# A change to a kernel

A Trainium2 kernel in raw Bass. Each change is traced through the code before it is run; then its result is given, and at the end why.

## The inputs

From the reference program:

~~~python
kernel_name = 'mk_conv_seq_d2_conv_nchw64_9b43a4'
_drawn_inputs = setup_inputs
def setup_inputs(seed: int = 0):
    np.random.seed(seed)
    _w = jnp.asarray
    def _rec_inputs():
        import jax
        import jax.numpy as jnp
        _gk = jax.random.key(seed)
        x = -0.0005207 + 1.001 * jax.random.normal(jax.random.fold_in(_gk, 1), (8, 64, 64, 64), jnp.float32)
        return x
    x = _rec_inputs()
    def _L0_conv_setup():
        import jax, jax.numpy as jnp
        import numpy as np
        INTER = 32
        def conv1x1(x, w, b):
            return jnp.einsum('bchw,oc->bohw', x, w) + b[None, :, None, None]
        key = jax.random.key(seed)
        ks = jax.random.split(key, 12)
        B, C, H, W = (8, 64, 64, 64)
        inter = INTER
        s_in = 1.0 / np.sqrt(C)
        s_int = 1.0 / np.sqrt(inter)
        return {'x': jax.random.normal(ks[0], (B, C, H, W), jnp.float32), 'g_w': jax.random.normal(ks[1], (inter, C), jnp.float32) * s_in, 'g_b': jax.random.normal(ks[2], (inter,), jnp.float32) * s_in, 'theta_w': jax.random.normal(ks[3], (inter, C), jnp.float32) * s_in, 'theta_b': jax.random.normal(ks[4], (inter,), jnp.float32) * s_in, 'phi_w': jax.random.normal(ks[5], (inter, C), jnp.float32) * s_in, 'phi_b': jax.random.normal(ks[6], (inter,), jnp.float32) * s_in, 'W_w': jax.random.normal(ks[7], (C, inter), jnp.float32) * s_int, 'W_b': jax.random.normal(ks[8], (C,), jnp.float32) * s_int, 'Wz1_w': jax.random.normal(ks[9], (C, inter), jnp.float32) * s_int, 'Wz1_b': jax.random.normal(ks[10], (C,), jnp.float32) * s_int, 'mb': jax.random.normal(ks[11], (inter, 256), jnp.float32)}
    _L0_conv_all = _L0_conv_setup()
    _L0_conv_in = {k: v for k, v in _L0_conv_all.items() if k in ('g_w', 'g_b', 'theta_w', 'theta_b', 'phi_w', 'phi_b', 'W_w', 'W_b', 'Wz1_w', 'Wz1_b', 'mb', )}
    del _L0_conv_all
    def _L1_conv_setup():
        import jax, jax.numpy as jnp
        import numpy as np
        key = jax.random.key(seed)
        k1, k2 = jax.random.split(key)
        B, C, H, W = (8, 64, 64, 64)
        x = jax.random.normal(k1, (B, C, H, W), dtype=jnp.float32)
        stdv = 1.0 / np.sqrt(C)
        weight = jax.random.uniform(k2, (C, C), dtype=jnp.float32, minval=-stdv, maxval=stdv)
        return {'x': x, 'weight': weight}
    _L1_conv_all = _L1_conv_setup()
    _L1_conv_in = {k: v for k, v in _L1_conv_all.items() if k in ('weight', )}
    del _L1_conv_all
    return {
        "x": x,
        "L0_conv_g_w": _L0_conv_in["g_w"],
        "L0_conv_g_b": _L0_conv_in["g_b"],
        "L0_conv_theta_w": _L0_conv_in["theta_w"],
        "L0_conv_theta_b": _L0_conv_in["theta_b"],
        "L0_conv_phi_w": _L0_conv_in["phi_w"],
        "L0_conv_phi_b": _L0_conv_in["phi_b"],
        "L0_conv_W_w": _L0_conv_in["W_w"],
        "L0_conv_W_b": _L0_conv_in["W_b"],
        "L0_conv_Wz1_w": _L0_conv_in["Wz1_w"],
        "L0_conv_Wz1_b": _L0_conv_in["Wz1_b"],
        "L0_conv_mb": _L0_conv_in["mb"],
        "L1_conv_weight": _L1_conv_in["weight"],
    }
def setup_inputs(seed=0):
    import zlib
    import numpy as np
    out = dict(_drawn_inputs(seed))
    spreads = {}
    factors = {'L0_conv_phi_b': 2.844}
    for name, (base, spread) in spreads.items():
        noise = np.random.default_rng([zlib.crc32(name.encode()), seed]).standard_normal(out[name].shape)
        drawn = base * np.exp(spread * noise) if base else spread * noise
        out[name] = jnp.asarray(drawn.astype(out[name].dtype))
    for name, factor in factors.items():
        out[name] = (out[name] * factor).astype(out[name].dtype)
    return out
~~~

## The kernel

This version passes the check below. Parts that the changes do not touch are left out, as marked.

~~~python
from contextlib import ExitStack
import concourse.bass as bass
from concourse import mybir
ALU = mybir.AluOpType
ACT = mybir.ActivationFunctionType
AX_X = mybir.AxisListType.X
F32 = mybir.dt.float32
F16 = mybir.dt.float16
BF16 = mybir.dt.bfloat16
U32 = mybir.dt.uint32
RMAX = bass.bass_isa.ReduceOp.max
P = 128
GROUP = 512
# ... lines 14 to 17 left out
def non_local_then_graph(nc, x, weights_in, wstat_in, bstat_in, out_w_in, out_b_in, g_bias_in,
                         bank_in, bank_t_in, ident_in, out):
    B, C, N = x.shape
    I = C // 2
    NG = N // GROUP
    NK = N // GROUP
    NC = N // P
    PER = GROUP // P
    BANK = bank_in.shape[1]
    BC = BANK // P
    S0 = 3 * I
    R0 = S0 + 2
    R1 = C + 2
    MAIN = [2 * I + 1, C + 1]
    BANKW = I + 1
    ACC = [PER * (MAIN[0] + BANKW), PER * MAIN[1]]
# ... lines 34 to 39 stand in the diff
        return b * NG + g
    def tile0(b, layer, g):
        return group_no(b, g) * T[layer]
    def splits0(who, b, layer, g):
        return group_no(b, g) * SPLITS[layer][who]
# ... lines 45 to 51 left out
    with ExitStack() as ctx:
        def sb(name, shape, dt):
            return ctx.enter_context(nc.sbuf_tensor(name, shape, dt))
        def psum(name, shape, dt):
            return ctx.enter_context(nc.psum_tensor(name, shape, dt))
        def sem(name):
            return ctx.enter_context(nc.semaphore(name))
        def sem_pair(name):
            return [sem(f"{name}_{layer}") for layer in range(2)]
# ... lines 61 to 68 left out
        b_out = sb("b_out", [P, 1], F32)
        g_bias = sb("g_bias", [P, PER * I], F32)
        bank = sb("bank", [P, BANK], F32)
        bank_t = sb("bank_t", [P, BC, I], F32)
        bank_val = sb("bank_val", [P, BC, 2 * I + 1], F16)
# ... lines 74 to 76 left out
        zero16 = sb("zero16", [32, GROUP], F16)
        x_sb = sb("x_sb", [P, N], F32)
        x16 = sb("x16", [P, N], F16)
        full32 = sb("full32", [S0, 2, GROUP], F32)
        q0 = sb("q0", [P, N], F16)
# ... lines 82 to 87 stand in the diff
        x1_full = sb("x1_full", [P, GROUP], F32)
        q1a = sb("q1a", [P, N], F16)
        k1a = sb("k1a", [P, N], F16)
        q1b = sb("q1b", [P, N], F16)
        k1b = sb("k1b", [P, N], F16)
        v1 = sb("v1", [P, NC, 2 * C + 1], F16)
        out_sb = sb("out_sb", [C, N], F32)
        w_exp = [sb(f"w_exp_{n}", [P, PER, GROUP], F32) for n in range(2)]
        w_rest = [sb(f"w_rest_{n}", [P, PER, GROUP], F16) for n in range(2)]
        e_bank = sb("e_bank", [P, BC, GROUP], F32)
        e_bank_rest = sb("e_bank_rest", [P, BC, GROUP], F16)
        bank_max = sb("bank_max", [C + 2, GROUP], F16)
        max_part = [sb(f"max_part_{n}", [P, PER, NK], F32) for n in range(2)]
# ... lines 101 to 103 left out
        recip = [sb(f"recip_{n}", [P, 2 * PER], F32) for n in range(2)]
        y_sum = sb("y_sum", [P, PER * I], F32)
        y_norm = [sb(f"y_norm_{n}", [P, PER, C], F32) for n in range(2)]
        y_t = sb("y_t", [C, GROUP], F32)
# ... lines 108 to 113 stand in the diff
        bound = sb("bound", [P, 6], F32)
        w_clamp = sb("w_clamp", [P, 5], F32)
        pow_up = sb("pow_up", [P, 6], F32)
# ... lines 117 to 145 stand in the diff
        scale_step = sem("scale_step")
        scale0_ready = sem("scale0_ready")
        scale1_ready = sem("scale1_ready")
        x_hi_ready = sem("x_hi_ready")
        x16_ready = sem("x16_ready")
        theta_psum_ready = sem("theta_psum_ready")
        phi_psum_ready = sem("phi_psum_ready")
        v_psum_ready = sem_pair("v_psum_ready")
        theta_ready = sem("theta_ready")
        phi_ready = sem("phi_ready")
# ... lines 156 to 158 left out
        stack0_ready = sem("stack0_ready")
        x1_hi_ready = sem("x1_hi_ready")
        x1_lo_ready = sem("x1_lo_ready")
# ... lines 162 to 176 left out
        y_seen = sem("y_seen")
        yt_psum_ready = sem_pair("yt_psum_ready")
        yt_free = sem_pair("yt_free")
        proj_psum_ready = sem("proj_psum_ready")
        x1_ready = sem("x1_ready")
# ... lines 182 to 190 left out
        exp_upper = [w_exp[n][:, :, :].bitcast(BF16) for n in range(2)]
        bank_upper = e_bank[:, :, :].bitcast(BF16)
        def upper(view, slot, first, count):
            return view[:, slot, 2 * first + 1:2 * (first + count):2]
# ... lines 195 to 224 stand in the diff
            sp.wait_ge(out_stored, (B * NG + 1) * 16)
        @block.tensor
        def _(pe):
            def row_tile(b, layer, g, kt, i):
                pe.wait_ge(row_free[layer], tile0(b, layer, g) + kt * PER + i + 1)
                queries = bass.ds(g * GROUP + i * P, P)
                keys = bass.ds(kt * GROUP, GROUP)
                if layer == 0:
                    mm = pe.matmul(row_ps[:, 0, :], q0[0:S0, queries], k0[0:S0, keys],
# ... lines 234 to 301 left out
            def turn_maxima(live, layer, g):
                images = dict(live)
                if layer == 0 and len(live) == 2:
                    pe.wait_ge(max_rows_ready[1], group_no(images[1], g) + 1)
                pe.wait_ge(max_cols_ready[layer], group_no(images[layer], g) + 1)
# ... lines 307 to 315 left out
            def clear_sums(b, layer, g):
                pe.wait_ge(acc_free[layer], group_no(b, g) + 1)
# ... lines 318 to 331 left out
            def last_steps(live, g, nxt, nxt2):
                kt = NK - 1
                for layer, b, s in last_order(live):
# ... lines 335 to 346 left out
                    elif nxt:
                        if ahead == T[layer]:
                            pe.wait_ge(max_rows_ready[layer], group_no(b, g + 1) + 1)
# ... lines 350 to 356 left out
            def turn_rows(live, layer, g):
# ... lines 358 to 361 left out
                elif layer == 0:
                    pe.wait_ge(yt_free[1], group_no(images[1], g) + 2)
                else:
                    pe.wait_ge(yt_free[0], group_no(images[0], g) + 1)
                pe.wait_ge(y_ready[layer], n + 2)
                pe.sem_inc(y_seen, 1)
# ... lines 368 to 370 left out
            def project_out(b, g):
                pe.wait_ge(yt_free[0], group_no(b, g) + 2)
                pe.wait_ge(x1_ready, group_no(b, g) + 1)
                pe.matmul(proj_ps[:, :], w_out[:, :], y_t[:, :], start=True, stop=True)\
# ... lines 375 to 381 stand in the diff
                        hooks[1][3] = lambda: turn_rows(live, 1, g - 1)
# ... lines 383 to 403 stand in the diff
                    pe.matmul(ps[:, i * w:(i + 1) * w], stack[:, tokens], w16[:, 0, c0:c1],
                              start=True, stop=False)
                    mm = pe.matmul(ps[:, i * w:(i + 1) * w], stack[:, tokens], w16[:, 1, c0:c1],
                                   start=False, stop=True)
                mm.then_inc(v_psum_ready[layer], 1)
# ... lines 409 to 412 left out
            def fill(live):
                images = dict(live)
                def tile(j, rows):
# ... lines 416 to 423 stand in the diff
                        pe.wait_ge(v_ready[1], n + 1)
                        project_values(1, j)
                    if rows:
# ... lines 427 to 439 stand in the diff
                    tile(j, True)
                if 0 in images:
                    pe.wait_ge(stack0_ready, group_no(images[0] + 1, 0) + 1)
                row_tiles(live, 0, NK - 1)
# ... lines 444 to 447 left out
                for layer, b in live:
                    pe.wait_ge(v_ready[layer], group_no(b + 1, 0) + 1)
            def passes(live):
                for layer, b in live:
                    turn_maxima(live, layer, 0)
                for layer, b in live:
                    pe.wait_ge(max_rows_ready[layer], group_no(b, 0) + 1)
# ... lines 455 to 480 left out
        def _(act):
            def exp_tile(b, layer, g, kt, c):
# ... lines 483 to 485 left out
                by = (logit[:, 0:1], scales1[:, LOGIT1])[layer]
                act.activation(w_exp[layer][:, c % PER, :], col_ps[:, layer, :], ACT.Exp,
                               scale=by).then_inc(exp_ready[layer], 1)
            def exp_bank(b, g, c):
# ... lines 490 to 492 left out
                act.activation(e_bank[:, c, :], col_ps[:, 0, :], ACT.Exp,
                               scale=logit[:, 1:2]).then_inc(exp_ready[0], 1)
            def max_rows(b, layer, g):
                act.wait_ge(max_psum_ready[layer], group_no(b, g) + 1)
                cols = bass.ds(g * GROUP, GROUP)
                if layer == 0:
                    act.activation(bank_max[C:C + 2, :], turn_ps[C:C + 2, :], ACT.Copy)
                    act.activation(q0[S0:R0, cols], turn_ps[S0:R0, :], ACT.Copy).then_inc(max_rows_ready[0], 1)
                else:
                    act.activation(q1b[C:R1, cols], turn_ps[C:R1, :], ACT.Copy).then_inc(max_rows_ready[1], 1)
            def take_sums(b, layer, g):
                act.wait_ge(exp_free[layer], tile0(b, layer, g) + T[layer] + PER)
                act.wait_ge(y_ready[layer], group_no(b, g) + 1)
                act.activation(acc_sb[layer][:, 0:ACC[layer]], acc_ps[layer][:, 0:ACC[layer]], ACT.Copy)\
                    .then_inc(acc_free[layer], 1)
            def group(live, g, nxt):
                with act.Fori(0, NK - 1) as kt:
                    for c in range(2, PER + 2):
                        for layer, b in live:
                            exp_tile(b, layer, g, kt, c)
                for layer, b, s in last_order(live):
                    tile = s + 2
                    if nxt and layer == 1 and tile == T[1] - 1:
                        max_rows(b, 1, g + 1)
                    if tile < NC:
                        exp_tile(b, layer, g, NK - 1, tile - NC + PER)
                    elif tile < T[layer]:
                        exp_bank(b, g, tile - NC)
                    elif nxt:
                        exp_tile(b, layer, g + 1, 0, tile - T[layer])
                    if nxt and layer == 0 and tile == T[0] - 1:
                        max_rows(b, 0, g + 1)
                for layer, b in live:
                    take_sums(b, layer, g)
            def passes(live):
# ... lines 528 to 531 left out
                        exp_tile(b, layer, 0, 0, tile)
                with act.Fori(0, NG - 1) as g:
                    group(live, g, True)
# ... lines 535 to 563 stand in the diff
                                act.wait_ge(stack0_ready, n + 1)
                            act.activation(full32[:, i, :], ps[0:S0, :], ACT.Identity,
                                           scale=factor[0:S0, i:i + 1], bias=b_scaled[0:S0, i:i + 1])
                            act.activation(stack[0:S0, cols], ps[0:S0, :], ACT.Identity,
                                           scale=factor[0:S0, i:i + 1], bias=b_scaled[0:S0, i:i + 1])\
                                .then_inc(done, 1)
                    if 1 in images:
# ... lines 571 to 576 stand in the diff
            round_of([(0, 0)])
            with act.Fori(0, B - 1) as b:
                round_of([(1, b), (0, b + 1)])
            round_of([(1, B - 1)])
        @block.gpsimd
        def _(pool):
            def split(b, layer, g, kt, c):
# ... lines 584 to 630 stand in the diff
            round_of([(1, B - 1)])
        @block.vector
        def _(v):
            def powers(peaks, width):
                bits = peaks.bitcast(U32)
# ... lines 636 to 645 stand in the diff
                v.tensor_copy(bound[:, 3:4], peak_all[:, :]).then_inc(scale_step, 1)
                v.wait_ge(scale_step, n + 2)
                v.scalar_tensor_tensor(bound[:, 4:5], bound[:, 2:3], stat_all[:, 4:5], out_const[:, :],
                                       ALU.mult, ALU.add).then_inc(scale_step, 1)
                v.wait_ge(scale_step, n + 3)
                v.tensor_tensor(bound[:, 4:5], bound[:, 4:5], peak_all[:, :], ALU.add).then_inc(scale_step, 1)
                v.wait_ge(scale_step, n + 4)
                v.tensor_tensor(bound[:, 5:6], bound[:, 4:5], stat_all[:, 3:4], ALU.mult).then_inc(scale_step, 1)
                v.wait_ge(scale_step, n + 5)
                v.tensor_scalar(bound[:, :], bound[:, :], TINY, None, ALU.max).then_inc(scale_step, 1)
# ... lines 656 to 661 stand in the diff
                v.tensor_scalar(sc1, pow_up[:, 4:6], 4.0, None, ALU.mult)
                v.tensor_scalar(inv1, pow_dn[:, 4:6], 0.125, None, ALU.mult).then_inc(scale_step, 1)
                v.wait_ge(scale_step, n + 8)
                v.scalar_tensor_tensor(factor[:, :], scale0[:, 0:3], inv0[:, 3:4], w_i[:, 0:3],
                                       ALU.mult, ALU.mult)
# ... lines 667 to 673 stand in the diff
                v.tensor_tensor(scales1_next[:, LOGIT1], inv1[:, 0:1], inv1[:, 0:1], ALU.mult)
                v.scalar_tensor_tensor(lift[:, 0:1], scale0[:, 0:1], LIFT, scale0[:, 1:2],
                                       ALU.mult, ALU.mult).then_inc(scale_step, 1)
                v.scalar_tensor_tensor(lift[:, 1:2], scale0[:, 1:2], LIFT / BANK_SCALE, w_s[:, 4:5],
                                       ALU.mult, ALU.mult)
                v.scalar_tensor_tensor(scales1_next[:, LIFT1], sc1[:, 0:1], LIFT, sc1[:, 0:1],
                                       ALU.mult, ALU.mult).then_inc(scale_step, 1)
                v.wait_ge(scale_step, n + 10)
# ... lines 682 to 696 stand in the diff
                chunks = bass.ds(j * PER, PER)
                dst = (v0, v1)[layer]
                lo = (I, C + 1)[layer]
                v.tensor_copy(dst[:, chunks, 0:w], here).then_inc(v_hi_ready[layer], 1)
                v.wait_ge(v_hi_ready[layer], n + 1)
                v.tensor_tensor(dst[:, chunks, lo:lo + w], here, dst[:, chunks, 0:w], ALU.subtract)\
                    .then_inc(v_ready[layer], 1)
# ... lines 704 to 707 left out
            def bank_row_max(b, g, t):
                v.wait_ge(row_ready[0], tile0(b, 0, g) + NC + t + 1)
                v.tensor_reduce(neg_max[0][:, PER + 2 * t:PER + 2 * t + 2],
                                row_ps[:, 0, :].rearrange("p (i k) -> p i k", k=BANK),
                                AX_X, ALU.max, negate=True).then_inc(row_free[0], 1)
# ... lines 713 to 730 left out
            def split_after(b, layer, g, kt, c):
# ... lines 732 to 734 left out
                v.tensor_tensor(w_rest[layer][:, c + 1, :], w_exp[layer][:, c + 1, :],
                                upper(exp_upper[layer], c + 1, 0, GROUP), ALU.subtract).then_inc(split_v[layer], 1)
# ... lines 737 to 744 left out
            def last_steps(live, g, nxt, nxt2):
                kt = NK - 1
                for layer, b, s in last_order(live):
# ... lines 748 to 756 left out
                    elif s == NC:
                        v.wait_ge(exp_ready[0], tile0(b, 0, g) + NC + 2)
                        v.tensor_tensor(e_bank_rest[:, 1, :], e_bank[:, 1, :], upper(bank_upper, 1, 0, GROUP),
                                        ALU.subtract).then_inc(split_v[0], 1)
            def normalise(b, layer, g):
# ... lines 762 to 765 left out
                by = recip[layer][:, 0:PER].unsqueeze(2)
                if layer:
                    v.reciprocal(recip[1][:, 0:PER], main[:, :, C]).then_inc(norm_step[1], 1)
# ... lines 769 to 776 left out
                v.reciprocal(recip[0][:, PER:], side[:, :, I]).then_inc(norm_step[0], 1)
                v.tensor_tensor(half, main[:, :, 0:I], main[:, :, I:2 * I], ALU.add).then_inc(norm_step[0], 1)
# ... lines 779 to 781 left out
                v.scalar_tensor_tensor(y_norm[0][:, :, I:C], side[:, :, 0:I], w_i[:, 4:5],
                                       recip[0][:, PER:].unsqueeze(2).broadcast_to([P, PER, I]),
                                       ALU.mult, ALU.mult).then_inc(y_ready[0], 1)
            def take_rows(b, layer, g):
                v.wait_ge(yt_psum_ready[layer], group_no(b, g) + 1)
                cols = bass.ds(g * GROUP, GROUP)
                if layer == 0:
                    v.tensor_copy(y_t[:, :], turn_ps[0:C, :]).then_inc(yt_free[0], 1)
# ... lines 790 to 803 stand in the diff
                        hooks[2][0] = lambda: take_rows(images[1], 1, g - 1)
# ... lines 805 to 815 stand in the diff
                with v.Fori(0, NG - 2) as g:
# ... lines 817 to 856 stand in the diff
                        bank_row_max(images[0], 0, t)
                for layer, b in live:
                    group_maxima(b, layer, 0)
# ... lines 860 to 865 left out
            v.memset(k0[S0:R0, :], 1.0).then_inc(consts_set, 1)
            v.memset(k1b[C:R1, :], 1.0).then_inc(consts_set, 1)
            v.memset(v0[:, :, 2 * I:2 * I + 1], 1.0).then_inc(consts_set, 1)
            v.memset(v1[:, :, C:C + 1], 1.0).then_inc(consts_set, 1)
            v.memset(bank_val[:, :, I:I + 1], 1.0).then_inc(consts_set, 1)
            for layer in range(2):
# ... lines 872 to 878 stand in the diff
            v.tensor_tensor(b_out[:, :], b_out2[:, 0:1], b_out2[:, 1:2], ALU.add).then_inc(consts_set, 1)
            v.tensor_reduce(stat[:, 0:6], w_stat[:, :, :], AX_X, ALU.add, apply_absolute_value=True)\
                .then_inc(stats_ready, 1)
            v.tensor_reduce(stat[:, 6:11], b_stat[:, :].unsqueeze(2), AX_X, ALU.max,
                            apply_absolute_value=True).then_inc(stats_ready, 1)
            v.tensor_reduce(stat[:, 11:15], w_stat[:, 0:4, :], AX_X, ALU.max, apply_absolute_value=True)\
                .then_inc(stats_ready, 1)
            v.tensor_reduce(stat[:, 15:16], bank[:, :], AX_X, ALU.max, apply_absolute_value=True)\
# ... lines 887 to 900 left out
            v.tensor_scalar(w_i[:, :], pow_dn[:, 0:5], 0.125, None, ALU.mult).then_inc(setup_step, 1)
# ... lines 902 to 905 left out
            v.tensor_scalar(bank32[:, :], bank[:, :], w_s[:, 4:5], None, ALU.mult).then_inc(setup_step, 1)
            v.wait_ge(setup_step, 7)
            v.tensor_copy(w16[:, 0, :], w_scaled[:, :])
            v.tensor_copy(bank_val[:, :, 0:I], bank_t[:, :, :])
            v.tensor_copy(bank_stack[:, :], bank32[:, :]).then_inc(setup_step, 1)
            v.wait_ge(setup_step, 8)
            v.tensor_tensor(w16[:, 1, :], w_scaled[:, :], w16[:, 0, :], ALU.subtract)
            v.tensor_tensor(bank_val[:, :, I + 1:], bank_t[:, :, :], bank_val[:, :, 0:I],
# ... lines 914 to 919 stand in the diff
            round_of([(1, B - 1)])
def kernel(x, L0_conv_g_w, L0_conv_g_b, L0_conv_theta_w, L0_conv_theta_b, L0_conv_phi_w, L0_conv_phi_b,
           L0_conv_W_w, L0_conv_W_b, L0_conv_Wz1_w, L0_conv_Wz1_b, L0_conv_mb, L1_conv_weight):
# ... lines 923 to 927 left out
    def rows(t):
# ... lines 929 to 936 left out
    arrays = {
# ... lines 938 to 941 left out
        "bstat": np.stack([np.tile(a(t), P // t.shape[0]) for t in (
            L0_conv_theta_b, L0_conv_phi_b, L0_conv_g_b, L0_conv_W_b, L0_conv_Wz1_b)], axis=1),
        "out_w": np.concatenate([np.tile(a(L0_conv_W_w).T, (1, 2)), np.tile(a(L0_conv_Wz1_w).T, (1, 2))], axis=0),
        "out_b": np.stack([np.tile(a(L0_conv_W_b), 2), np.tile(a(L0_conv_Wz1_b), 2)], axis=1),
        "g_bias": np.tile(a(L0_conv_g_b), (P, GROUP // P)),
# ... lines 947 to 958 left out
~~~

## The check

Each version is built for the chip and then run in the instruction-level simulator with its race detector on. The run must end, and the outputs must be finite and agree with the reference within bounds. A version can fail by a data race, a semaphore race, a deadlock, NaN or inf, wrong values, a read of memory that it has not written, or a refusal by the build. The simulator fills memory that was never written with NaN and refuses most reads of bytes that still belong to an earlier tile. The race detector takes semaphore waits and drains, with what follows from them, as order. Queue order serves between TensorE's matmuls and transposes, except in the row-tile case below; on another engine it does not order a compute instruction's write after an earlier compute instruction's read, whatever the distance. It also counts as data races, when nothing orders them, two engines on one PSUM bank and 32-partition quadrant, reads included; two matmuls from different row tiles of one tiling mode into one bank and quadrant; and two Pool instructions in which different Q7 cores both read or both write the same 16 partitions, the cores being counted from each operand's start partition. A wait on an engine's compute instruction covers its earlier compute instructions. Most reads of SBUF or PSUM bytes last written under another tensor's name are refused, padding included.

## Change 1, to the kernel above

~~~diff
--- before.py
+++ after.py
@@ -34,6 +34,7 @@
     T = [NC + BC, NC]
     BANK_SCALE = float(I) ** -0.5
     WCOLS = [(0, S0), (S0, 2 * S0), (2 * S0, 2 * S0 + I), (2 * S0 + I, 2 * S0 + I + C)]
+    HEAD = 5
     assert S0 <= 96 and BC == 2 and PER == 4 and NG == NK and B > 2
     SPLITS = [(NK + 1, 3 * NK + 1), (2 * NK, 2 * NK)]
     def group_no(b, g):
@@ -82,6 +83,7 @@
         k0 = sb("k0", [P, N], F16)
         bank32 = sb("bank32", [P, BANK], F32)
         bank_stack = sb("bank_stack", [P, BANK], F16)
+        x_keep = sb("x_keep", [P, GROUP], F32)
         v0 = sb("v0", [P, NC, 2 * I + 1], F16)
         v32 = [sb("v32_0", [P, PER * I], F32), sb("v32_1", [P, PER * C], F32)]
         x1 = sb("x1", [P, N], F32)
@@ -108,6 +110,7 @@
         NSTAT = 6 + 5 + 4 + 1
         stat = sb("stat", [P, NSTAT], F32)
         stat_all = sb("stat_all", [P, NSTAT], F32)
+        peak_part = sb("peak_part", [P, NG], F32)
         peak = sb("peak", [P, 1], F32)
         peak_all = sb("peak_all", [P, 1], F32)
         out_const = sb("out_const", [P, 1], F32)
@@ -117,29 +120,33 @@
         pow_dn = sb("pow_dn", [P, 6], F32)
         w_s = sb("w_s", [P, 5], F32)
         w_i = sb("w_i", [P, 5], F32)
-        scale0 = sb("scale0", [P, 4], F32)
-        inv0 = sb("inv0", [P, 4], F32)
-        factor = sb("factor", [P, 3], F32)
-        b_scaled = sb("b_scaled", [P, 2], F32)
+        SCALES = 24
+        scales_next = sb("scales_next", [P, SCALES], F32)
+        scales_now = sb("scales_now", [P, SCALES], F32)
+        scales1 = sb("scales1", [P, 7], F32)
         g_bias_scaled = sb("g_bias_scaled", [P, PER * I], F32)
-        logit = sb("logit", [P, 2], F32)
-        lift = sb("lift", [P, 2], F32)
-        scales1_next = sb("scales1_next", [P, 7], F32)
-        scales1 = sb("scales1", [P, 7], F32)
+        def layer0_scales(tile):
+            return [tile[:, a:e] for a, e in ((0, 4), (4, 8), (8, 11), (11, 13), (13, 15), (15, 17))]
+        scale0, inv0, factor, b_scaled, logit, lift = layer0_scales(scales_now)
         SC1, INV1, FACTOR1, LOGIT1, LIFT1 = (slice(0, 2), slice(2, 4), slice(4, 5), slice(5, 6), slice(6, 7))
         row_ps = psum("row_ps", [P, 2, GROUP], F32)
         col_ps = psum("col_ps", [P, 2, GROUP], F32)
         acc_ps = [psum(f"acc_ps_{n}", [P, GROUP], F32) for n in range(2)]
         turn_ps = psum("turn_ps", [P, GROUP], F32)
         proj_ps = psum("proj_ps", [P, GROUP], F32)
+        theta_ps, v0_ps = col_ps[:, 0, :], col_ps[:, 1, :]
         phi_ps, v1_ps = acc_ps
         weights_loaded = sem("weights_loaded")
         x_loaded = sem("x_loaded")
+        x_last_loaded = sem("x_last_loaded")
         out_stored = sem("out_stored")
         consts_set = sem("consts_set")
         stats_ready = sem("stats_ready")
         stats_all_ready = sem("stats_all_ready")
         setup_step = sem("setup_step")
+        peak_part_ready = sem("peak_part_ready")
+        image_kept = sem("image_kept")
+        scales1_set = sem("scales1_set")
         peak_ready = sem("peak_ready")
         peak_seen = sem("peak_seen")
         peak_all_ready = sem("peak_all_ready")
@@ -195,30 +202,37 @@
         block = ctx.enter_context(nc.Block())
         @block.sync
         def _(sp):
-            def load_group(b, g):
+            def load_group(b, g, done):
                 cols = bass.ds(g * GROUP, GROUP)
                 for half in range(2):
                     sp.dma_start(x_sb[half * C:(half + 1) * C, cols],
-                                 x[bass.ds(b, 1), :, cols].rearrange("a c n -> (a c) n")).then_inc(x_loaded, 16)
+                                 x[bass.ds(b, 1), :, cols].rearrange("a c n -> (a c) n")).then_inc(done, 16)
             def store_group(b, g):
                 cols = bass.ds(g * GROUP, GROUP)
                 sp.wait_ge(yt_free[1], group_no(b, g) + 2)
                 sp.dma_start(out[bass.ds(b, 1), :, cols].rearrange("a c n -> (a c) n"),
                              out_sb[:, cols]).then_inc(out_stored, 16)
-            def reload_group(b, g):
-                sp.wait_ge(x1_ready, group_no(b, g) + 2)
-                load_group(b + 1, g)
             sp.sem_inc(out_stored, 16)
-            with sp.Fori(0, NG) as g:
-                load_group(0, g)
+            with sp.Fori(0, NG - 1) as g:
+                load_group(0, g, x_loaded)
+            load_group(0, NG - 1, x_last_loaded)
             for dst, src in WEIGHT_LOADS:
                 sp.dma_start(dst, src).then_inc(weights_loaded, 16)
-            with sp.Fori(0, NG) as g:
-                reload_group(0, g)
+            with sp.Fori(0, NG - 1) as g:
+                sp.wait_ge(x1_ready, group_no(0, g) + 2)
+                load_group(1, g, x_loaded)
+            sp.wait_ge(image_kept, 1)
+            load_group(1, NG - 1, x_last_loaded)
             with sp.Fori(0, B - 2) as b:
-                with sp.Fori(0, NG) as g:
+                with sp.Fori(0, NG - 1) as g:
                     store_group(b, g)
-                    reload_group(b + 1, g)
+                    sp.wait_ge(x1_ready, group_no(b + 1, g) + 2)
+                    load_group(b + 2, g, x_loaded)
+                sp.wait_ge(image_kept, b + 2)
+                load_group(b + 2, NG - 1, x_last_loaded)
+                store_group(b, NG - 1)
+            sp.sem_inc(x_loaded, (NG - 1) * 32)
+            sp.sem_inc(x_last_loaded, 32)
             with sp.Fori(B - 2, B) as b:
                 with sp.Fori(0, NG) as g:
                     store_group(b, g)
@@ -375,7 +389,7 @@
                     .then_inc(proj_psum_ready, 1)
             def head(live, g, nxt, finish):
                 images = dict(live)
-                hooks = {kt: {} for kt in range(4)}
+                hooks = {kt: {} for kt in range(HEAD)}
                 hooks[0]["clear"] = True
                 if finish:
                     if 1 in images:
@@ -383,21 +397,21 @@
                     if 0 in images:
                         hooks[2][1] = lambda: turn_rows(live, 0, g - 1)
                         hooks[3][1] = lambda: project_out(images[0], g - 1)
-                for kt in range(4):
+                for kt in range(HEAD):
                     steps(live, g, kt, nxt, hooks[kt])
             def rest(live, g, nxt, nxt2):
-                with pe.Fori(4, NK - 1) as kt:
+                with pe.Fori(HEAD, NK - 1) as kt:
                     steps(live, g, kt, nxt)
                 last_steps(live, g, nxt, nxt2)
             def project_image(j):
                 cols = bass.ds(j * GROUP, GROUP)
-                for ps, (c0, c1), done in ((proj_ps, WCOLS[0], theta_psum_ready),
+                for ps, (c0, c1), done in ((theta_ps, WCOLS[0], theta_psum_ready),
                                            (phi_ps, WCOLS[1], phi_psum_ready)):
                     pe.matmul(ps[0:S0, :], w16[:, 0, c0:c1], x16[:, cols], start=True, stop=False)
                     pe.matmul(ps[0:S0, :], w16[:, 1, c0:c1], x16[:, cols], start=False, stop=True)\
                         .then_inc(done, 1)
             def project_values(layer, j):
-                stack, ps, (c0, c1) = ((x16, proj_ps, WCOLS[2]), (q1a, v1_ps, WCOLS[3]))[layer]
+                stack, ps, (c0, c1) = ((x16, v0_ps, WCOLS[2]), (q1a, v1_ps, WCOLS[3]))[layer]
                 w = c1 - c0
                 for i in range(PER):
                     tokens = bass.ds(j * GROUP + i * P, P)
@@ -416,8 +430,10 @@
                     if 0 in images:
                         n = group_no(images[0], j)
                         pe.wait_ge(x16_ready, n + 1)
+                        pe.wait_ge(phi_ready, n + 1)
+                        project_image(j)
                         pe.wait_ge(v_ready[0], n + 1)
-                        project_image(j)
+                        project_values(0, j)
                     if 1 in images:
                         n = group_no(images[1], j)
                         pe.wait_ge(x1_lo_ready, n + 2)
@@ -427,13 +443,8 @@
                         if 0 in images:
                             pe.wait_ge(stack0_ready, group_no(images[0], j) + 1)
                         row_tiles(live, 0, j - 1)
-                    if 0 in images:
-                        pe.wait_ge(phi_ready, group_no(images[0], j) + 1)
-                        project_values(0, j)
                 for layer, b in live:
                     pe.wait_ge(acc_free[layer], group_no(b, 0) + 1)
-                if 0 in images:
-                    pe.wait_ge(x1_ready, group_no(images[0], 0) + 1)
                 pe.sem_inc(y_seen, 1)
                 tile(0, False)
                 with pe.Fori(1, NK) as j:
@@ -535,29 +546,29 @@
                 group(live, NG - 1, False)
             def fill(live):
                 images = dict(live)
-                if 1 in images:
-                    act.wait_ge(scale1_ready, images[1] + 1)
-                if 0 in images:
-                    act.wait_ge(scale0_ready, images[0] + 1)
-                with act.Fori(0, NK) as j:
+                def image_hi(j):
+                    cols = bass.ds(j * GROUP, GROUP)
+                    act.activation(x16[:, cols], x_sb[:, cols], ACT.Copy, scale=scale0[:, 3:4])\
+                        .then_inc(x_hi_ready, 1)
+                def x1_hi(j):
+                    cols = bass.ds(j * GROUP, GROUP)
+                    n = group_no(images[1], j)
+                    act.wait_ge(x1_ready, n + 2)
+                    act.wait_ge(x1_lo_ready, n + 1)
+                    by = scales1[:, 0:1]
+                    act.activation(k1a[:, cols], x1[:, cols], ACT.Copy, scale=by)
+                    act.activation(x1_full[:, :], x1[:, cols], ACT.Copy, scale=by)
+                    act.activation(q1a[0:C, cols], x1[0:C, cols], ACT.Copy, scale=by[0:C])
+                    act.activation(q1b[0:C, cols], x1[0:C, cols], ACT.Copy, scale=by[0:C])\
+                        .then_inc(x1_hi_ready, 1)
+                def tile(j, more):
                     cols = bass.ds(j * GROUP, GROUP)
                     if 0 in images:
-                        act.activation(x16[:, cols], x_sb[:, cols], ACT.Copy, scale=scale0[:, 3:4])\
-                            .then_inc(x_hi_ready, 1)
-                    if 1 in images:
-                        n = group_no(images[1], j)
-                        act.wait_ge(x1_ready, n + 2)
-                        act.wait_ge(x1_lo_ready, n + 1)
-                        by = scales1[:, 0:1]
-                        act.activation(k1a[:, cols], x1[:, cols], ACT.Copy, scale=by)
-                        act.activation(x1_full[:, :], x1[:, cols], ACT.Copy, scale=by)
-                        act.activation(q1a[0:C, cols], x1[0:C, cols], ACT.Copy, scale=by[0:C])
-                        act.activation(q1b[0:C, cols], x1[0:C, cols], ACT.Copy, scale=by[0:C])\
-                            .then_inc(x1_hi_ready, 1)
-                    if 0 in images:
+                        if more:
+                            image_hi(j + 1)
                         n = group_no(images[0], j)
                         for i, (ps, stack, come, done) in enumerate(
-                                ((proj_ps, q0, theta_psum_ready, theta_ready),
+                                ((theta_ps, q0, theta_psum_ready, theta_ready),
                                  (phi_ps, k0, phi_psum_ready, phi_ready))):
                             act.wait_ge(come, n + 1)
                             if i == 0:
@@ -571,6 +582,17 @@
                         act.wait_ge(v_psum_ready[1], group_no(images[1], j) + 1)
                         act.activation(v32[1][:, :], v1_ps[:, 0:PER * C], ACT.Copy, scale=scales1[:, FACTOR1])\
                             .then_inc(v32_ready[1], 1)
+                        if more:
+                            x1_hi(j + 1)
+                if 0 in images:
+                    act.wait_ge(scale0_ready, images[0] + 1)
+                    image_hi(0)
+                if 1 in images:
+                    act.wait_ge(scale1_ready, images[1] + 1)
+                    x1_hi(0)
+                with act.Fori(0, NK - 1) as j:
+                    tile(j, True)
+                tile(NK - 1, False)
             def round_of(live):
                 fill(live)
                 passes(live)
@@ -584,47 +606,63 @@
                 pool.wait_ge(exp_ready[layer], tile0(b, layer, g) + kt * PER + c + 1)
                 pool.tensor_tensor(w_rest[layer][:, c, :], w_exp[layer][:, c, :],
                                    upper(exp_upper[layer], c, 0, GROUP), ALU.subtract).then_inc(split_p[layer], 1)
-            def group(live, g):
+            def group(live, g, last=False):
                 images = dict(live)
-                with pool.Fori(0, NK) as kt:
+                def tile(kt):
                     for c in (0, 2):
                         for layer, b in live:
                             split(b, layer, g, kt, c)
                     if 0 in images:
                         split(images[0], 0, g, kt, 3)
+                with pool.Fori(0, NK - 1) as kt:
+                    tile(kt)
+                if last and 0 in images:
+                    peak_over_partitions(images[0] + 1)
+                tile(NK - 1)
                 if 0 in images:
                     pool.wait_ge(exp_ready[0], tile0(images[0], 0, g) + NC + 1)
                     pool.tensor_tensor(e_bank_rest[:, 0, :], e_bank[:, 0, :], upper(bank_upper, 0, 0, GROUP),
                                        ALU.subtract).then_inc(split_p[0], 1)
+            def peak_over_partitions(b):
+                pool.wait_ge(peak_ready, b + 1)
+                pool.sem_inc(peak_seen, 1)
+                pool.partition_all_reduce(peak_all[:, :], peak[:, :], P, RMAX).then_inc(peak_all_ready, 1)
             def round_of(live):
                 images = dict(live)
+                def x1_lo(j, alone):
+                    cols = bass.ds(j * GROUP, GROUP)
+                    if not alone:
+                        pool.wait_ge(stack0_ready, group_no(images[0], j) + 1)
+                    pool.wait_ge(x1_hi_ready, group_no(images[1], j) + 1)
+                    pool.tensor_tensor(k1b[0:C, cols], x1_full[0:C, :], k1a[0:C, cols], ALU.subtract)
+                    pool.tensor_tensor(q1a[C:P, cols], x1_full[C:P, :], k1a[C:P, cols], ALU.subtract)\
+                        .then_inc(x1_lo_ready, 1)
+                def stack0_lo(j):
+                    cols = bass.ds(j * GROUP, GROUP)
+                    n = group_no(images[0], j)
+                    if 1 in images:
+                        pool.wait_ge(x1_lo_ready, group_no(images[1], j) + 2)
+                    pool.wait_ge(theta_ready, n + 1)
+                    pool.tensor_tensor(q0[I:2 * I, cols], full32[I:2 * I, 0, :], q0[I:2 * I, cols],
+                                       ALU.subtract)
+                    pool.wait_ge(phi_ready, n + 2)
+                    pool.tensor_tensor(k0[2 * I:S0, cols], full32[2 * I:S0, 1, :], k0[2 * I:S0, cols],
+                                       ALU.subtract).then_inc(stack0_ready, 1)
+                if 1 in images:
+                    x1_lo(0, True)
+                with pool.Fori(0, NK - 1) as j:
+                    if 0 in images:
+                        stack0_lo(j)
+                    if 1 in images:
+                        x1_lo(j + 1, 0 not in images)
                 if 0 in images:
-                    pool.wait_ge(peak_ready, images[0] + 1)
-                    pool.sem_inc(peak_seen, 1)
-                    pool.partition_all_reduce(peak_all[:, :], peak[:, :], P, RMAX).then_inc(peak_all_ready, 1)
-                with pool.Fori(0, NK) as j:
-                    cols = bass.ds(j * GROUP, GROUP)
-                    if 1 in images:
-                        if 0 in images:
-                            pool.wait_ge(stack0_ready, group_no(images[0], j) + 1)
-                        pool.wait_ge(x1_hi_ready, group_no(images[1], j) + 1)
-                        pool.tensor_tensor(k1b[0:C, cols], x1_full[0:C, :], k1a[0:C, cols], ALU.subtract)
-                        pool.tensor_tensor(q1a[C:P, cols], x1_full[C:P, :], k1a[C:P, cols], ALU.subtract)\
-                            .then_inc(x1_lo_ready, 1)
-                    if 0 in images:
-                        n = group_no(images[0], j)
-                        if 1 in images:
-                            pool.wait_ge(x1_lo_ready, group_no(images[1], j) + 2)
-                        pool.wait_ge(theta_ready, n + 1)
-                        pool.tensor_tensor(q0[I:2 * I, cols], full32[I:2 * I, 0, :], q0[I:2 * I, cols],
-                                           ALU.subtract)
-                        pool.wait_ge(phi_ready, n + 1)
-                        pool.tensor_tensor(k0[2 * I:S0, cols], full32[2 * I:S0, 1, :], k0[2 * I:S0, cols],
-                                           ALU.subtract).then_inc(stack0_ready, 1)
-                with pool.Fori(0, NG) as g:
+                    stack0_lo(NK - 1)
+                with pool.Fori(0, NG - 1) as g:
                     group(live, g)
+                group(live, NG - 1, last=True)
             pool.wait_ge(stats_ready, 8)
             pool.partition_all_reduce(stat_all[:, :], stat[:, :], P, RMAX).then_inc(stats_all_ready, 1)
+            peak_over_partitions(0)
             round_of([(0, 0)])
             with pool.Fori(0, B - 1) as b:
                 round_of([(1, b), (0, b + 1)])
@@ -636,10 +674,16 @@
                 v.tensor_scalar(pow_dn[:, 0:width].bitcast(U32), bits, EXPONENT, None, ALU.bitwise_and)
                 return v.tensor_scalar(pow_up[:, 0:width].bitcast(U32), bits, EXPONENT, EXPONENT,
                                        ALU.bitwise_xor, ALU.bitwise_and)
+            def peak_of_group(g):
+                v.tensor_reduce(peak_part[:, bass.ds(g, 1)], x_sb[:, bass.ds(g * GROUP, GROUP)], AX_X, ALU.max,
+                                apply_absolute_value=True).then_inc(peak_part_ready, 1)
+            def peak_of_next(b, g):
+                v.wait_ge(x_loaded, (b * (NG - 1) + g + 1) * 32)
+                peak_of_group(g)
             def image_scales(b):
                 n = b * 11
-                v.tensor_reduce(peak[:, :], x_sb[:, :], AX_X, ALU.max, apply_absolute_value=True)\
-                    .then_inc(peak_ready, 1)
+                v.wait_ge(peak_part_ready, group_no(b + 1, 0))
+                v.tensor_reduce(peak[:, :], peak_part[:, :], AX_X, ALU.max).then_inc(peak_ready, 1)
                 v.wait_ge(peak_all_ready, b + 1)
                 v.scalar_tensor_tensor(bound[:, 0:3], stat_all[:, 0:3], peak_all[:, 0:1], stat_all[:, 6:9],
                                        ALU.mult, ALU.add).then_inc(scale_step, 1)
@@ -656,6 +700,8 @@
                 v.wait_ge(scale_step, n + 6)
                 powers(bound[:, :], 6).then_inc(scale_step, 1)
                 v.wait_ge(scale_step, n + 7)
+                scale0, inv0, factor, b_scaled, logit, lift = layer0_scales(scales_next)
+                scales1_next = scales_next[:, SCALES - 7:]
                 sc1, inv1 = scales1_next[:, SC1], scales1_next[:, INV1]
                 v.tensor_scalar(scale0[:, :], pow_up[:, 0:4], 4.0, None, ALU.mult)
                 v.tensor_scalar(inv0[:, :], pow_dn[:, 0:4], 0.125, None, ALU.mult)
@@ -667,7 +713,6 @@
                 v.scalar_tensor_tensor(scales1_next[:, FACTOR1], sc1[:, 1:2], inv1[:, 0:1], w_i[:, 3:4],
                                        ALU.mult, ALU.mult)
                 v.tensor_tensor(b_scaled[:, :], b_stat[:, 0:2], scale0[:, 0:2], ALU.mult)
-                v.tensor_scalar(g_bias_scaled[:, :], g_bias[:, :], scale0[:, 2:3], None, ALU.mult)
                 v.tensor_tensor(logit[:, 0:1], inv0[:, 0:1], inv0[:, 1:2], ALU.mult)
                 v.scalar_tensor_tensor(logit[:, 1:2], inv0[:, 1:2], BANK_SCALE, w_i[:, 4:5],
                                        ALU.mult, ALU.mult)
@@ -682,15 +727,20 @@
                 v.tensor_scalar(lift[:, :], lift[:, :], LIFT_MOST, None, ALU.min)
                 v.tensor_scalar(scales1_next[:, LIFT1], scales1_next[:, LIFT1], LIFT_MOST, None, ALU.min)\
                     .then_inc(scale_step, 1)
-                v.wait_ge(scale_step, n + 11)
-                v.memset(recip[0][:, :], 1.0).then_inc(scale0_ready, 1)
+            def take_scales(b):
+                v.wait_ge(scale_step, (b + 1) * 11)
+                v.tensor_copy(scales1[:, :], scales_now[:, SCALES - 7:]).then_inc(scales1_set, 1)
+                v.wait_ge(scales1_set, b + 1)
+                v.tensor_copy(scales_now[:, :], scales_next[:, :]).then_inc(scale0_ready, 1)
+                v.wait_ge(scale0_ready, b + 1)
+                v.tensor_scalar(g_bias_scaled[:, :], g_bias[:, :], scale0[:, 2:3], None, ALU.mult)
             def values(b, layer, j):
                 n = group_no(b, j)
                 w = (I, C)[layer]
                 here = v32[layer][:, :]
                 if layer == 0:
                     v.wait_ge(v_psum_ready[0], n + 1)
-                    v.scalar_tensor_tensor(here, proj_ps[:, 0:PER * w], factor[:, 2:3], g_bias_scaled[:, :],
+                    v.scalar_tensor_tensor(here, v0_ps[:, 0:PER * w], factor[:, 2:3], g_bias_scaled[:, :],
                                            ALU.mult, ALU.add).then_inc(v32_ready[0], 1)
                 v.wait_ge(v32_ready[layer], n + 1)
                 here = here.rearrange("p (i c) -> p i c", c=w)
@@ -790,14 +840,15 @@
                 else:
                     v.tensor_tensor(out_sb[:, cols], turn_ps[0:C, :], x1[0:C, cols], ALU.add)\
                         .then_inc(yt_free[1], 1)
-            def add_image(b, g):
+            def add_image(b, g, last=False):
                 cols = bass.ds(g * GROUP, GROUP)
+                image = x_keep[:, :] if last else x_sb[:, cols]
                 v.wait_ge(proj_psum_ready, group_no(b, g) + 1)
-                v.scalar_tensor_tensor(x1[:, cols], proj_ps[:, :], b_out[:, :], x_sb[:, cols],
+                v.scalar_tensor_tensor(x1[:, cols], proj_ps[:, :], b_out[:, :], image,
                                        ALU.add, ALU.add).then_inc(x1_ready, 1)
             def head(live, g, nxt, finish):
                 images = dict(live)
-                hooks = {kt: {} for kt in range(4)}
+                hooks = {kt: {} for kt in range(HEAD)}
                 if finish:
                     hooks[0][3] = lambda: [normalise(b, layer, g - 1) for layer, b in live]
                     if 1 in images:
@@ -805,11 +856,17 @@
                     if 0 in images:
                         hooks[3][0] = lambda: take_rows(images[0], 0, g - 1)
                         hooks[3][3] = lambda: add_image(images[0], g - 1)
-                for kt in range(4):
+                        hooks[4][3] = lambda: peak_of_next(images[0] + 1, g - 1)
+                for kt in range(HEAD):
                     steps(live, g, kt, nxt, hooks[kt])
             def rest(live, g, nxt, nxt2):
-                with v.Fori(4, NK - 1) as kt:
+                with v.Fori(HEAD, NK - 1) as kt:
                     steps(live, g, kt, nxt)
+                if not nxt and 0 in dict(live):
+                    next_image = dict(live)[0] + 1
+                    v.wait_ge(x_last_loaded, (next_image + 1) * 32)
+                    peak_of_group(NG - 1)
+                    image_scales(next_image)
                 last_steps(live, g, nxt, nxt2)
             def passes(live):
                 head(live, 0, True, False)
@@ -817,40 +874,48 @@
                     rest(live, g, True, True)
                     head(live, g + 1, True, True)
                 rest(live, NG - 2, True, False)
+                images = dict(live)
+                if 0 in images:
+                    v.tensor_copy(x_keep[:, :], x_sb[:, (NG - 1) * GROUP:]).then_inc(image_kept, 1)
                 head(live, NG - 1, False, True)
                 rest(live, NG - 1, False, False)
                 for layer, b in live:
                     normalise(b, layer, NG - 1)
+                if 0 in images:
+                    take_scales(images[0] + 1)
                 for layer, b in live:
                     take_rows(b, layer, NG - 1)
-                    if layer == 0:
-                        add_image(b, NG - 1)
+                if 0 in images:
+                    v.memset(q1b[C:R1, :], 0.0).then_inc(scale1_ready, 1)
+                    add_image(images[0], NG - 1, last=True)
             def row_maxima(live, g, kt):
                 for i in range(PER):
                     for layer, b in live:
                         row_max(b, layer, g, kt, i)
             def fill(live):
                 images = dict(live)
-                def tile(j, rows):
+                def image_lo(j):
                     cols = bass.ds(j * GROUP, GROUP)
+                    v.wait_ge(x_hi_ready, group_no(images[0], j) + 1)
+                    v.scalar_tensor_tensor(x16[C:P, cols], x_sb[C:P, cols], scale0[C:P, 3:4], x16[C:P, cols],
+                                           ALU.mult, ALU.subtract).then_inc(x16_ready, 1)
+                def tile(j, rows, more):
                     if 0 in images:
-                        v.wait_ge(x_hi_ready, group_no(images[0], j) + 1)
-                        v.scalar_tensor_tensor(x16[C:P, cols], x_sb[C:P, cols], scale0[C:P, 3:4], x16[C:P, cols],
-                                               ALU.mult, ALU.subtract).then_inc(x16_ready, 1)
+                        if more:
+                            image_lo(j + 1)
+                        values(images[0], 0, j)
                     if rows:
                         row_maxima(live, 0, j - 1)
-                    for layer, b in live:
-                        values(b, layer, j)
+                    if 1 in images:
+                        values(images[1], 1, j)
+                if 0 in images:
+                    image_lo(0)
                 if 1 in images:
-                    v.tensor_copy(scales1[:, :], scales1_next[:, :])
                     v.wait_ge(out_stored, (group_no(images[1], 0) + 1) * 16)
-                    v.memset(q1b[C:R1, :], 0.0).then_inc(scale1_ready, 1)
-                if 0 in images:
-                    v.wait_ge(x_loaded, group_no(images[0] + 1, 0) * 32)
-                    image_scales(images[0])
-                tile(0, False)
-                with v.Fori(1, NK) as j:
-                    tile(j, True)
+                tile(0, False, True)
+                with v.Fori(1, NK - 1) as j:
+                    tile(j, True, True)
+                tile(NK - 1, True, False)
                 row_maxima(live, 0, NK - 1)
                 if 0 in images:
                     for t in range(BC):
@@ -872,7 +937,7 @@
                 for free, count in ((row_free, 1), (exp_free, PER), (acc_free, 1), (y_ready, 1), (yt_free, 1),
                                     (v_ready, 1)):
                     v.sem_inc(free[layer], count)
-            for free in (x1_ready, stack0_ready, x1_lo_ready):
+            for free in (x1_ready, stack0_ready, x1_lo_ready, phi_ready):
                 v.sem_inc(free, 1)
             v.wait_ge(weights_loaded, WEIGHTS_IN)
             v.tensor_copy(ident16[:, :], ident[:, :]).then_inc(consts_set, 1)
@@ -914,6 +979,14 @@
                             ALU.subtract).then_inc(consts_set, 3)
             v.tensor_tensor(bank_stack[I:2 * I, :], bank32[I:2 * I, :], bank_stack[I:2 * I, :],
                             ALU.subtract).then_inc(setup_step, 1)
+            v.wait_ge(x_loaded, (NG - 1) * 32)
+            v.wait_ge(x_last_loaded, 32)
+            v.memset(peak_part[:, :], 0.0)
+            with v.Fori(0, NG) as g:
+                peak_of_group(g)
+            v.memset(scales_now[:, :], 1.0)
+            image_scales(0)
+            take_scales(0)
             round_of([(0, 0)])
             with v.Fori(0, B - 1) as b:
                 round_of([(1, b), (0, b + 1)])
~~~

### Trace

1. Hunks in order.
- `HEAD = 5`.
- SBUF `x_keep`, `peak_part` [128, 8] fp32.
- `scales_next`, `scales_now` [128, 24] hold the scale tiles as slices; `theta_ps`, `v0_ps` become the two banks of `col_ps`.
- Semaphores `x_last_loaded`, `peak_part_ready`, `image_kept`, `scales1_set`.
- SP: group 7 loads count on `x_last_loaded`, gated by `image_kept`; two closing `sem_inc`.
- PE: five head steps; `project_values(0, j)` moves up; `phi_ready` wait moves; `x1_ready` wait removed.
- ACT: `image_hi`, `x1_hi` run one tile ahead.
- Pool: `peak_over_partitions` moves to setup and the last group; `phi_ready` wait becomes `n + 2`.
- DVE: `peak_of_group`, `peak_of_next`, `take_scales`, `x_keep` copy, `image_lo` one tile ahead, `phi_ready` pre-increment, new setup tail.

Sizes: B = 8, C = 64, N = 4096, NG = NK = 8, I = 32, S0 = 96.

2. Setup tail on VectorE, `peak_part`.
`v.memset(peak_part[:, :], 0.0)` writes all 8 columns and carries no `then_inc`. The next instruction is trip g = 0 of `peak_of_group`: `v.tensor_reduce(peak_part[:, bass.ds(g, 1)], x_sb[...])`, which writes column 0. Trip 7 writes column 7. `peak_of_group` holds no wait, and both `x_loaded` waits stand before the memset. Is the write of column 0 ordered after the memset's write of the same bytes? No semaphore can cover the memset until a later instruction increments one; the first is the reduce itself (`peak_part_ready` 0 to 1), and the first wait on it is `v.wait_ge(peak_part_ready, 8)` after the loop. The check grants queue order between TensorE instructions only and names write-after-read on other engines as unordered. For two writes on VectorE, the Trainium skill ("VectorE: DVE Perf Modes") states only that the per-op drain is not a visibility fence and that a same-engine read after a write needs a semaphore; on write after write it does not say. The printed lines give this pair no wait and no explicit drain: an unordered pair on every schedule, if same-engine writes are counted.

3. Setup tail, `scales_now`.
`v.memset(scales_now[:, :], 1.0)` has no increment either. It is followed in `image_scales(0)` by `.then_inc(peak_ready, 1)` and many `scale_step` increments. `take_scales(0)` waits `scale_step >= 11` before reading `scales_now[:, 17:]`; a wait on a later instruction covers the memset. Ordered.

4. `scale_step` count. Increments per image: `bound[:, 0:3]` 1, copy 2, 3, 4, 5, max 6, `powers` 7, `inv1` 8, `lift[:, 0:1]` 9, `LIFT1` 10, final min 11. This agrees with `n = b * 11` and with `(b + 1) * 11`. All 24 columns of `scales_next` are written: 0 to 16 by the six layer-0 slices, 17 to 23 by SC1, INV1, FACTOR1, LOGIT1, LIFT1.

5. `g_bias_scaled`. `take_scales(0)` ends with `v.tensor_scalar(g_bias_scaled, g_bias, scale0[:, 2:3], ...)`, now after the `scale0_ready` increment and without one of its own. The reader is `values(0, 0, 0)`. Between them VectorE issues `image_lo(0)` (`x16_ready` to 1) and `image_lo(1)`. PE waits `x16_ready >= 1` before `project_values(0, 0)`, which increments `v_psum_ready[0]`, and `values` waits on that. The chain covers the earlier write.

6. `peak_part` in later images. `peak_part_ready` is 8 after setup; per round 7 `peak_of_next` (g − 1 = 0..6) plus 1 in `rest` gives 16 for `image_scales(1)`, matching `group_no(2, 0) = 16`. The rewrite of column 0 follows the reduce into `peak`, covered by `peak_ready` to Pool to `peak_all_ready`, waited on VectorE. Closed.

7. `x_loaded` as a partial count. `peak_of_next(1, 0)` waits `(1*7 + 0 + 1)*32 = 256`: 224 from image 0 plus two DMAs of group 0. Could group 1's DMAs fill that count? SP issues them after `x1_ready >= group_no(0, 1) + 2 = 3`, reached at `add_image(0, 1)` in head g = 2, after `peak_of_next(1, 0)` and its wait in head g = 1. Group 6: wait (7+6+1)*32 = 448, and image 2 group 0 needs `x1_ready >= 10`, a round later. No overlap there. For the absent image 8, the waits are (56 + g + 1)*32 = 1824..2016, with real loads ending at 8*224 = 1792. `sp.sem_inc(x_loaded, 224)` jumps to 2016 in one step. It is issued by the sequencer after `sp.wait_ge(image_kept, 7)` and the wait inside `store_group(5, 7)`, `yt_free[1] >= 49`, given by `take_rows(5, 1, 7)` at the end of round 6. VectorE has then passed its waits for 1792 and `x_last_loaded >= 256`, so the bump follows all real completions. Closed.

8. `x_keep`. The copy reads `x_sb[:, 3584:]` and increments `image_kept` (1 in round 0); SP waits `image_kept >= 1`, then `b + 2`, before overwriting group 7. Earlier readers `image_hi(7)` and `image_lo(7)` are covered through `x_hi_ready` and VectorE's later increment. `add_image(last=True)` reads `x_keep` after several self-waits. The next copy into `x_keep` follows that read a round later, behind `x1_ready` consumers. No fault found.

9. `phi_ready`. It starts at 1. PE tile n waits `n + 1`: 1 for n = 0, and for n = 1 the value 2, set when ACT has read phi of tile 0, after its theta reads. Pool waits `n + 2` for tile n's phi. Consistent, so `theta_ps` and `phi_ps` rewrites are ordered. `v0_ps` rewrite waits `v_ready[0] >= n + 1`.

10. `col_ps` reuse. At a new round PE writes `col_ps` banks 0 and 1 after `acc_free[layer] >= group_no(b, 0) + 1`, set by ACT's `take_sums`, later than its `exp_tile` reads. In round 1 `live = [(1, 0), (0, 1)]`, `acc_free[0] >= 9` covers round 0. On entry to passes PE waits `stack0_ready` and `v_ready` for all eight tiles. Theta in bank 0 is read by ACT, values in bank 1 by VectorE: separate banks. The column-tile writes are in left-out lines.

11. `scales_now` overwrite in `take_scales(b + 1)`. ACT reads `logit` and `scales1` in `exp_tile`; `take_scales` follows `normalise(b, layer, 7)`, whose waits are in left-out lines and are not decided here. ACT's next readers wait `scale0_ready >= images[0] + 1` and `scale1_ready`, incremented by the `q1b` memset after both copies. `scale1_ready` is 1 after round 0, matching `images[1] + 1`.

12. `v.memset(q1b[C:R1, :], 0.0)` now ends the round. ACT's `max_rows` writes and PE's reads of those rows precede the sums that `normalise` of layer 1 consumes; the linking waits are left out.

13. Deadlock test on the last group. Pool stops before `tile(7)` for `peak_ready >= b + 2`; VectorE gives it in `rest` after steps kt = 6, which need only splits Pool has issued. `x_last_loaded` needs `image_kept`, given before head 7, and SP's earlier waits `x1_ready` for group 6, given in head 7. No cycle. `Fori(5, 7)` has two trips.

14. Weighing. The counts, the deadlock test and the PSUM reuse close on printed lines. The pair in step 2, memset of `peak_part` against the first reduce into column 0, has no wait or drain, occurs on every schedule and comes first, in setup. The doubt is whether two writes on one VectorE queue are counted. Steps 11 and 12 remain possible later races. The forecast is a data race on `peak_part`.

Verdict before the run: it fails with a data race (chance of passing: 42 in 100).

### Result

The version failed with a data race.

~~~text
RaceCondition: Single-core race (core 0)
WRITE(peak_part) without proper synchronization with prior op WRITE(peak_part) which is DVE instruction #34, but this WRITE is only synchronized with DVE instructions through #30.
Prior Instruction I-11047 : DVE Memset wait:S[x_last_loaded]>=32 out=[dt.float32@peak_part_set:[[8, 128], [1, 8]]] mode=Const constant=0 
Current Instruction I-11053 : DVE TensorReduce out=[dt.float32@peak_part_set:R[DVE_tmp_11062][[8, 128], [1, 1]]] in=[dt.float32@x_sb_set:R[DVE_tmp_11058][[4096, 128], [1, 512]]] op=AluOpType.max axis=AxisListType.X apply_absolute_value=True  update:S[peak_part_ready]++1
~~~

## Trying a fix

Step 2 found it: Memset #34 and the TensorReduce both write column 0 of `peak_part`. Coverage ends at #30, the `bank_stack` copy behind `v.wait_ge(setup_step, 8)`. Moved before that copy, the memset falls under the same wait. Step 3 shows the `scales_now` memset is already ordered.

~~~diff
--- before.py
+++ after.py
@@ -973,4 +973,5 @@
             v.tensor_copy(w16[:, 0, :], w_scaled[:, :])
             v.tensor_copy(bank_val[:, :, 0:I], bank_t[:, :, :])
+            v.memset(peak_part[:, :], 0.0)
             v.tensor_copy(bank_stack[:, :], bank32[:, :]).then_inc(setup_step, 1)
             v.wait_ge(setup_step, 8)
@@ -982,5 +983,4 @@
             v.wait_ge(x_loaded, (NG - 1) * 32)
             v.wait_ge(x_last_loaded, 32)
-            v.memset(peak_part[:, :], 0.0)
             with v.Fori(0, NG) as g:
                 peak_of_group(g)
~~~

The memset now precedes the `bank_stack` copy, whose increment brings `setup_step` to 8; VectorE waits for 8 before all eight reduces, so every column is ordered. No semaphore count or space total changes. The risk is a second fault that this early stop hid, in the round-end writes of `scales_now` or `q1b`, which rest on left-out waits. The printed chains for loads, `phi_ready` and PSUM reuse close, so a pass is likelier than not. Chance of passing: 77 in 100.

The patched version passed the check.

The run confirms that the moved memset is ordered before all eight reduces, and that nothing else fails the check; the patched version was not run on a chip. The patch cures the fault and adds no wait or increment; no part of the change is given up. Deleting the memset is another place to mend: the eight trips write every column before `image_scales(0)` reads them.

## Why change 1 failed

The deciding rule comes from the message: the check counts two writes of the same bytes on VectorE, and queue order alone does not order the later one after the earlier one. The kernel before the change had no `peak_part`, so it had no such pair. Whether the unordered pair does harm on a chip is unsettled.

The trace in hindsight. Step 2 decided it: it named the memset, the first reduce into `peak_part`, and the missing wait between them. Step 12 is loose in one phrase: the `q1b` memset does not end the round, since `add_image(images[0], NG - 1, last=True)` follows it; nothing decided rests on that.

The message settles the doubt of steps 2 and 14. Step 2's "states only" is too narrow, since the page it names also says that the next operation ordinarily does not start until the pipeline empties, and that one which is not held starts earlier. The patched version only moves that memset and keeps `take_scales` and the `q1b` memset unchanged, so the possible later races of steps 11 and 12 raised nothing in the simulator. Steps 10, 11 and 12 rested partly on left-out lines and said so. Step 13 did too and did not say so: what VectorE's steps up to kt = 6 need from Pool stands partly in left-out lines. So step 14 goes too far where it says that the deadlock test and the PSUM reuse close on printed lines, and the text before the patched run does so where it says that the printed chains for PSUM reuse close. The passing run is what shows that the check finds no fault there.

To carry over. When a change puts one VectorE write ahead of another to the same bytes, check that a drain, or a semaphore wait that covers the first write, stands between the two. A wait that covers only instructions before the first write does not order the pair. Check also whether the later writes already cover every byte before the first read.
